# Self-attention, normalisation, shared and routed expert feed-forward, final normalisation

A Trainium2 kernel in raw Bass, and a series of changes to it. Each change is traced through the code, then its result is given.

For each of eight batches the kernel computes attention of 512 tokens by 16 heads. PE forms scores and weighted sums in PSUM, ScalarE takes the exponentials and VectorE does the parts and divisions. The routing of one batch runs beside the attention of the next: VectorE picks eight of 64 experts per token, `post_pos` turns each kept choice into a row of `records`, and the GpSimd queue scatters the token records there with 32 indirect DMAs per batch. When all scatters have landed, 16 steps of four experts each load their 128-slot blocks, run the expert network, and add the weighted rows into the DRAM buffers `sums`; the three buffers are then summed and normalised. Counting semaphores such as `scattered`, `taken`, `weighted` and `added` order the engines and the DMAs.

## The inputs

The reference program's inputs, by name, type and shape:

~~~text
L0_attn_x: float32 [8, 512, 128]
L0_ffn_gate_weight: float32 [64, 128]
L0_ffn_e_bias: float32 [64]
L0_ffn_w1: float32 [64, 64, 128]
L0_ffn_w2: float32 [64, 128, 64]
L0_ffn_w3: float32 [64, 64, 128]
L0_ffn_shared_gate: float32 [128, 128]
L0_ffn_shared_up: float32 [128, 128]
L0_ffn_shared_down: float32 [128, 128]
~~~

## The kernel

This version passes the check below. Parts that the changes do not touch are left out, as marked.

~~~python
from contextlib import ExitStack
import concourse.bass as bass
from concourse import mybir
ALU = mybir.AluOpType
ACT = mybir.ActivationFunctionType
AX = mybir.AxisListType
F32 = mybir.dt.float32
BF16 = mybir.dt.bfloat16
I32 = mybir.dt.int32
U32 = mybir.dt.uint32
P = 128
BATCHES, TOKENS, DIM = 8, 512, 128
HEADS = 16
HD = DIM // HEADS
TILES = TOKENS // P
VCOLS = HD + 1
PARTS = 3
ROWS = 6 * HD
HEAD_ROWS = 64
SHIFT_LIMIT = 60.0
EXPERTS, TOP, GROUPS, TOP_GROUPS = 64, 8, 8, 4
PER_GROUP = EXPERTS // GROUPS
CAP = 128
SLOTS = EXPERTS * CAP
FF = 64
SCALE = 2.5
NORM_EPS = 1e-5
ALL_TOKENS = BATCHES * TOKENS
REC = DIM + EXPERTS + 1
W_COL, TOK_COL = DIM, DIM + EXPERTS
SUMS = 3
ACC_ROWS = ALL_TOKENS + CAP
GROUP_OF = 4
STEPS = EXPERTS // GROUP_OF
BELOW_ALL = -1e30
LARGEST_LOG = 1e19
QUAD = 4
QUADS = HEADS // QUAD
UNITS = 2 * QUADS
SLOTS_PER_BATCH = 2 * UNITS
CHUNKS = 2 * HEADS
BANK = {"mean": 1, "lr0": 0, "lr1": 1, "xt": 0, "gate": 1, "logits": 0, "up": 0, "lr2": 1, "down": 0, "lr3": 1,
        "pos": 0, "lr4": 1, "totals": 0, "lr5": 1, "lr6": 0, "lr7": 1}
SLOT_OF = {"mean": 0, "lr0": 3, "lr1": 4, "xt": 5, "logits": 6, "gate": 6, "up": 7, "lr2": 9, "down": 9, "lr3": 11,
           "pos": 12, "lr4": 13, "totals": 13, "lr5": 14, "lr6": 15, "lr7": 15}
NORM_SLOT, X1T_SLOT, EXP_SLOT, SIGMOID_SLOT = 3, 5, 6, 7
ACT_TAKES = {3: 11, 6: 15}
COPY_SLOT = {0: 7, 1: 10, 2: 14, 3: 2}
TURN_SLOT = {0: 8, 1: 10, 2: 14, 3: 2}
PREP_JOBS = ["mean"] + [f"lr{j}" for j in range(8)]
POST_JOBS = ["xt", "logits", "gate", "up", "down", "pos", "totals"]
WEIGHT_JOBS = EXPERTS // 4 + EXPERTS // 8
PHASES = {"prologue": ["mean"], "first": PREP_JOBS, "mid": list(SLOT_OF), "last": POST_JOBS, "epilogue": POST_JOBS}
RUNS = {"prologue": 1, "first": 1, "mid": BATCHES - 2, "last": 1, "epilogue": 1}
PREP_STEPS = ["high", "rest", "middle", "low", "r24", "r40", "l0", "l24", "l40",
              "square", "norms", "largest", "slow", "neg_small", "shift"]
POST_STEPS = (["y"] + [f"stats{i}" for i in range(4)] + [f"moments{i}" for i in range(4)]
# ... lines 58 to 63 left out
ACT_POST_STEPS = ["log", "rstd0", "exp_gate", "gate_log", "gate_sigmoid"]
SUM_STEPS = ["half", "y"] + [f"stats{i}" for i in range(4)] + [f"moments{i}" for i in range(4)]
SCALE_STEPS = ["minus_mean", "veps", "r2", "vr2", "corr", "rstd", "offset"]
def post_norm_block(nc, x, gate_w, e_bias, w1, w2, w3, s_gate, s_up, s_down, out):
    with ExitStack() as ctx:
        def sb(name, shape, dt=F32):
            return ctx.enter_context(nc.sbuf_tensor(name, shape, dt))
        def psum(name, shape, dt=F32):
            return ctx.enter_context(nc.psum_tensor(name, shape, dt))
        def sem(name):
            return ctx.enter_context(nc.semaphore(name))
        records = nc.dram_tensor("records", (SLOTS, REC), F32, kind="Internal").ap()
        sums = [nc.dram_tensor(f"sums{j}", (ACC_ROWS, DIM), F32, kind="Internal").ap() for j in range(SUMS)]
        ident = sb("ident", [P, P])
        ident_b = sb("ident_b", [P, P], BF16)
        mean_w = sb("mean_w", [P, P])
        before_b = sb("before_b", [P, P], BF16)
        ones_b = sb("ones_b", [P, P], BF16)
        lower = sb("lower", [P, GROUPS, GROUPS])
        slot_base_i = sb("slot_base_i", [P, EXPERTS], I32)
        slot_base = sb("slot_base", [P, EXPERTS])
        token_i = sb("token_i", [P, TILES], I32)
        token = sb("token", [P, TILES])
        eps = sb("eps", [P, 1])
        blank_i = sb("blank_i", [P, 1], I32)
        blank = sb("blank", [P, REC])
        bias = sb("bias", [P, EXPERTS])
        small_w = sb("small_w", [P, 4, P])
        small_T = sb("small_T", [P, 4, P])
        large = sb("large", [P, 2 * EXPERTS * P])
        w13 = large[:, 0:EXPERTS * P].rearrange("p (e c) -> p e c", c=P)
        w2n = sb("w2n", [P, EXPERTS, FF])
        X = sb("X", [P, BATCHES * TILES * DIM])
        V = sb("V", [P, TILES, HEADS, VCOLS])
# ... lines 98 to 101 left out
        largest_all = sb("largest_all", [P, 1])
        slow_flag = sb("slow_flag", [P, BATCHES], I32)
        neg_small = sb("neg_small", [P, 1])
        shift = sb("shift", [P, BATCHES])
        shift_now = sb("shift_now", [P, 1])
        AK = sb("AK", [P, TILES, HEADS, HEAD_ROWS], BF16)
        AQ = sb("AQ", [P, TILES, HEADS, HEAD_ROWS], BF16)
        LR = sb("LR", [P, HEADS // 2, 2, TOKENS], BF16)
        E = large[:, EXPERTS * P:].rearrange("p (u i k t) -> p u i k t", u=2, i=QUAD, k=2)
        OT = sb("OT", [P, TOKENS])
        rden = sb("rden", [P, TILES, QUAD])
        O = sb("O", [P, TILES, DIM])
# ... lines 114 to 159 left out
        Z = sb("Z", [P, BATCHES * TILES * DIM])
# ... lines 161 to 182 left out
        def y(q, i):
            return part(q, 0)[:, i * DIM:(i + 1) * DIM]
        def part(q, j):
            return large[:, (q * SUMS + j) * TILES * DIM:(q * SUMS + j + 1) * TILES * DIM]
        def normed(q):
            return part(q, 1)
        def adds_before(j, s):
            return len(range(j, GROUP_OF * s, SUMS))
        S = psum("S", [P, 4, 512])
        PV = [psum(f"PV{o}", [P, 512]) for o in range(2)]
        M = [psum(f"M{o}", [P, 512]) for o in range(2)]
# ... lines 194 to 215 left out
        pv_recip = sem("pv_recip")
        pv_read = sem("pv_read")
        v_built = sem("v_built")
        shift_taken = sem("shift_taken")
        row_scored = sem("row_scored")
        row_read = sem("row_read")
        row_parts = sem("row_parts")
        post = sem("post")
        act_post = sem("act_post")
        scattered = [sem(f"scattered{k}") for k in range(2)]
        record = sem("record")
        w2_cleared = sem("w2_cleared")
        slots_loaded = [sem(f"slots_loaded{j}") for j in range(4)]
        x_turned = sem("x_turned")
        x_copied = sem("x_copied")
        up_done = sem("up_done")
        exp_up = sem("exp_up")
        silu = sem("silu")
        sigmoid = sem("sigmoid")
        h_turned = sem("h_turned")
        h_copied = sem("h_copied")
        down_done = sem("down_done")
        weighted = sem("weighted")
        taken = sem("taken")
        added = [sem(f"added{j}") for j in range(SUMS)]
        parts_loaded = [sem(f"parts_loaded{q}") for q in range(BATCHES)]
        summed = sem("summed")
        last_scaled = sem("last_scaled")
        normed_done = sem("normed_done")
        act_fin = sem("act_fin")
        stored = sem("stored")
        carrier = sem("carrier")
        block = ctx.enter_context(nc.Block())
        def wait(eng, s, value):
            if isinstance(value, int):
                if value > 0:
                    eng.wait_ge(s, value)
            else:
                eng.wait_ge(s, value)
                eng.sem_inc(carrier, 1)
        class Steps:
            def __init__(self, eng, s, names, base):
                self.eng, self.s, self.names, self.base, self.order = eng, s, names, base, 0
            def step(self, name, ins):
                assert self.names[self.order] == name, (self.names[self.order], name)
                self.order += 1
                ins.then_inc(self.s, 1)
            def after(self, name):
                wait_next(self.eng, self.s, self.base + self.names.index(name) + 1)
            def after_alone(self, name):
                wait(self.eng, self.s, self.base + self.names.index(name) + 1)
        def wait_next(eng, s, value):
            if not isinstance(value, int) or value > 0:
                eng.wait_ge(s, value)
# ... lines 270 to 276 left out
        def job(phase, b, name):
            bank = BANK[name]
            here = [j for j in PHASES[phase] if BANK[j] == bank]
            return bank, jobs_before(phase, b, bank) + here.index(name)
        epilogue_end = [jobs_before("epilogue", 0, o) + sum(BANK[j] == o for j in POST_JOBS) for o in range(2)]
        def prep_at(q, step):
            return q * len(PREP_STEPS) + PREP_STEPS.index(step) + 1
        def post_at(p, step):
            return p * len(POST_STEPS) + POST_STEPS.index(step) + 1
        def act_post_at(p, step):
            return p * len(ACT_POST_STEPS) + ACT_POST_STEPS.index(step) + 1
        def sum_at(q, step):
            return q * len(SUM_STEPS) + SUM_STEPS.index(step) + 1
        def scale_at(q, step):
            return q * len(SCALE_STEPS) + SCALE_STEPS.index(step) + 1
        def tokens_of(t, q, i=0, n=TILES):
            return t[:, bass.ds(q * TILES * DIM + i * DIM, n * DIM)]
        def loads_of(s, u):
            return 4 * (s - u % 4) + 16
        def last_of_all(p):
            return isinstance(p, int) and p == BATCHES - 1
        def record_of(p):
            return recs[p % 2], indices[p % 2]
        def scatters_before(p):
            return 16 * TILES * TOP * (p // 2)
        def iterations(eng, body):
            body("first", 0)
            for b in range(1, BATCHES - 1):
                body("mid", b)
            body("last", BATCHES - 1)
        SETUP = 16
        @block.sync
        def _(sp):
            for q in range(BATCHES):
                if q > 0:
                    sp.wait_ge(x_loaded, 16 * q)
                sp.dma_start(tokens_of(X, q).rearrange("p (i d) -> p i d", i=TILES),
                             x[q].rearrange("(i p) d -> p i d", p=P)).then_inc(x_loaded, 16)
                if q == 0:
                    sp.dma_start(small_w[0:EXPERTS, 0, :], gate_w).then_inc(small_loaded, 16)
                    sp.dma_start(small_w[:, 1, :], s_gate).then_inc(small_loaded, 16)
                    sp.dma_start(small_w[:, 2, :], s_up).then_inc(small_loaded, 16)
                    sp.dma_start(small_w[:, 3, :], s_down).then_inc(small_loaded, 16)
                    sp.dma_start(bias[:, :], e_bias.rearrange("(a e) -> a e", a=1).to_broadcast([P, EXPERTS])
                                 ).then_inc(small_loaded, 16)
            sp.wait_ge(setup, SETUP)
            sp.wait_ge(small_ready, 3)
            sp.dma_start(records.rearrange("(e c) r -> c e r", c=CAP),
                         blank[:, :].unsqueeze(1).to_broadcast([P, EXPERTS, REC])).then_inc(records_blank, 16)
            for j in range(1, SUMS):
                sp.dma_start(sums[j].rearrange("(p r) d -> p r d", p=P),
                             blank[:, 0:DIM].unsqueeze(1).to_broadcast([P, ACC_ROWS // P, DIM])
                             ).then_inc(dram_blank, 16)
            sp.dma_start(sums[0][ALL_TOKENS:ACC_ROWS, :], blank[:, 0:DIM]).then_inc(dram_blank, 16)
            sp.dma_start(w13[0:FF, :, :], w1.rearrange("e f h -> f e h")).then_inc(weights_loaded, 16)
            sp.dma_start(w13[FF:P, :, :], w3.rearrange("e f h -> f e h")).then_inc(weights_loaded, 16)
            sp.dma_start(w2n[:, :, :], w2.rearrange("e h f -> h e f")).then_inc(weights_loaded, 16)
            for q in range(BATCHES):
                bank, n = job("epilogue" if q == BATCHES - 1 else "last" if q == BATCHES - 2 else "mid", q + 1, "down")
                sp.wait_ge(read[bank], n + 1)
                sp.dma_start(sums[0][q * TOKENS:(q + 1) * TOKENS, :].rearrange("(i p) d -> p i d", p=P),
                             tokens_of(Z, q).rearrange("p (i d) -> p i d", i=TILES)).then_inc(dram_blank, 16)
            for k in range(2):
                sp.wait_ge(scattered[k], 16 * BATCHES // 2 * TILES * TOP)
            def load_slots(s, u):
                if not isinstance(s, int) or s >= 4:
                    wait(sp, x_turned, s - 3)
                    wait(sp, taken, s - 3)
                sp.dma_start(slots_in[:, u, :].rearrange("p (i r) -> p i r", i=GROUP_OF),
                             records[bass.ds(s * GROUP_OF * CAP, GROUP_OF * CAP), :].rearrange("(i c) r -> c i r", c=CAP)
                             ).then_inc(slots_loaded[u], 16)
            for s in range(4):
                load_slots(s, s)
            with sp.Fori(1, STEPS // 4) as r:
                for u in range(4):
                    load_slots(4 * r + u, u)
            def load_part(q, j, signal):
                sp.dma_start(part(q, j).rearrange("p (i d) -> p i d", i=TILES),
                             sums[j][q * TOKENS:(q + 1) * TOKENS, :].rearrange("(i p) d -> p i d", p=P)
                             ).then_inc(signal, 16)
            for j in (1, 2, 0):
                sp.wait_ge(added[j], 16 * adds_before(j, STEPS))
                load_part(0, j, parts_loaded[0])
            for q in range(1, BATCHES):
                for j in range(SUMS):
                    load_part(q, j, parts_loaded[q])
            for q in range(BATCHES):
                sp.wait_ge(normed_done, q + 1)
                sp.dma_start(out[q].rearrange("(i p) d -> p i d", p=P),
                             normed(q).rearrange("p (i d) -> p i d", i=TILES)).then_inc(stored, 16)
            sp.wait_ge(stored, 16 * BATCHES)
        @block.gpsimd
        def _(pool):
            last_slot = pool.to_reg(SLOTS - 1)
            last_row = pool.to_reg(ACC_ROWS - 1)
            def fill(t, value):
                nc.gpsimd.memset(t, value).then_inc(setup, 1)
            fill(mean_w[:, :], 1.0 / TOKENS)
            fill(ident[:, :], 0.0)
            fill(ident_b[:, :], 0.0)
            fill(ones_b[:, :], 1.0)
            fill(before_b[:, :], 1.0)
            fill(lower[:, :, :], 1.0)
            fill(AQ[:, :, :, ROWS:HEAD_ROWS], 0.0)
            fill(AK[:, :, :, ROWS:ROWS + PARTS], 1.0)
            fill(AK[:, :, :, ROWS + PARTS:HEAD_ROWS], 0.0)
            fill(V[:, :, :, HD:VCOLS], 1.0)
            fill(count[:, :], 0.0)
            fill(eps[:, :], NORM_EPS)
            fill(blank[:, 0:TOK_COL], 0.0)
            nc.gpsimd.iota(slot_base_i[:, :], [[-CAP, EXPERTS]], base=SLOTS, channel_multiplier=0).then_inc(setup, 1)
            nc.gpsimd.iota(token_i[:, :], [[P, TILES]], base=0, channel_multiplier=1).then_inc(setup, 1)
            nc.gpsimd.iota(blank_i[:, :], [[0, 1]], base=ALL_TOKENS, channel_multiplier=1).then_inc(setup, 1)
            pool.wait_ge(setup, SETUP)
            for t in (ident, ident_b):
                nc.gpsimd.affine_select(out=t[:, :], in_=t[:, :], compare_op=ALU.not_equal, fill=1.0, base=0,
                                        pattern=[[-1, P]], channel_multiplier=1).then_inc(constants, 1)
            nc.gpsimd.affine_select(out=before_b[:, :], in_=before_b[:, :], compare_op=ALU.is_gt, fill=0.0, base=0,
                                    pattern=[[1, P]], channel_multiplier=-1).then_inc(constants, 1)
            nc.gpsimd.affine_select(out=lower[:, :, :], in_=lower[:, :, :], compare_op=ALU.is_gt, fill=0.0, base=0,
                                    pattern=[[1, GROUPS], [-1, GROUPS]], channel_multiplier=0).then_inc(constants, 1)
            def reduce_all(q):
                wait(pool, prep, prep_at(q, "largest"))
                nc.gpsimd.partition_all_reduce(largest_all[:, :], largest[:, :], P, bass.bass_isa.ReduceOp.max
                                               ).then_inc(all_reduced, 1)
            def scatter(p):
                rec, index = record_of(p)
                wait(pool, post, post_at(p, "x1_3"))
                wait(pool, scattered[p % 2], scatters_before(p))
                if not last_of_all(p):
                    nc.gpsimd.tensor_copy(rec[:, :, 0:DIM], x1[:, :, :]).then_inc(record, 1)
                nc.gpsimd.tensor_copy(rec[:, :, TOK_COL], token[:, :]).then_inc(record, 1)
                wait(pool, record, 3 * p + 3)
                nc.gpsimd.tensor_scalar(token[:, :], token[:, :], float(TOKENS), None, ALU.add).then_inc(record, 1)
                wait(pool, record, 3 * p + 4)
                wait(pool, post, post_at(p, "index"))
                for i in range(TILES):
                    for k in range(TOP):
                        pool.indirect_dma_start(
                            records, bass.IndirectOffsetOnAxis(ap=index[:, i * TOP + k:i * TOP + k + 1], axis=0),
                            rec[:, i, :], None, bounds_check=last_slot, oob_is_err=False).then_inc(scattered[p % 2], 16)
            def batch(phase, b):
                if phase != "last":
                    reduce_all(b + 1)
                if phase != "first":
                    scatter(b - 1)
            reduce_all(0)
            pool.wait_ge(records_blank, 16)
            pool.wait_ge(small_ready, 3)
            pool.sem_inc(record, 1)
            iterations(pool, batch)
            scatter(BATCHES - 1)
            pool.wait_ge(dram_blank, 16 * (SUMS + BATCHES))
            def add_rows(s, u):
                wait(pool, weighted, s + 1)
                for i in range(GROUP_OF):
                    n = GROUP_OF * s + i
                    wait(pool, added[n % SUMS], 16 * (n // SUMS))
                    pool.indirect_dma_start(
                        sums[n % SUMS], bass.IndirectOffsetOnAxis(ap=target[:, u, i:i + 1], axis=0),
                        ye[:, u, i, :], None, bounds_check=last_row, oob_is_err=True,
                        compute_op=ALU.add).then_inc(added[n % SUMS], 16)
            for s in range(STEPS):
                add_rows(s, s % 2)
            def scales(q, u):
                g = nc.gpsimd
                t = Steps(pool, last_scaled, SCALE_STEPS, q * len(SCALE_STEPS))
                wait(pool, summed, sum_at(q, "moments3"))
                if q >= 2:
                    wait(pool, normed_done, q - 1)
                    wait(pool, last_scaled, scale_at(q - 2, "offset"))
                t.step("minus_mean", g.tensor_scalar(minus_mean[:, u, :], last_moments[:, u, :, 0], -1.0, None, ALU.mult))
                t.step("veps", g.tensor_scalar(last_veps[:, u, :], last_moments[:, u, :, 1], NORM_EPS, None, ALU.add))
                wait(pool, act_fin, 2 * q + 2)
                t.step("r2", g.tensor_tensor(last_r2[:, u, :], last_rstd0[:, u, :], last_rstd0[:, u, :], ALU.mult))
                t.after("r2")
# ... lines 453 to 462 left out
        def _(pe):
# ... lines 464 to 490 left out
            def xt_copied(phase, b):
                bank, n = job(phase, b, "xt")
                wait_next(pe, read[bank], n + 1)
            def gate(phase, b, p):
                m = begin(phase, b, "gate")
                pe.matmul(M[m][:, :], small_T[:, 1, :], x1T[:, :], start=True, stop=True).then_inc(written[m], 1)
            def logits(phase, b, p):
                xt_copied(phase, b)
# ... lines 499 to 503 left out
            def up(phase, b, p):
                m = begin(phase, b, "up")
                pe.matmul(M[m][:, :], small_T[:, 2, :], x1T[:, :], start=True, stop=True).then_inc(written[m], 1)
            def down(phase, b, p):
                bank, n = job(phase, b, "up")
# ... lines 509 to 590 left out
            def batch(phase, b):
                for o in range(2):
                    wait(pe, read[o], jobs_before(phase, b, o) - 1)
                wait(pe, prep, prep_at(b, "shift"))
                row_maxima(phase, b)
                for slot in range(SLOTS_PER_BATCH):
                    u, half = slot // 2, slot % 2
                    score(b, u, 2 * half)
                    if slot == 0 and "mean" in PHASES[phase]:
                        run_job(phase, b, "mean")
                    if u > 0:
                        weigh(b, u - 1, half)
                    elif phase != "first":
                        weigh(b - 1, UNITS - 1, half)
                    score(b, u, 2 * half + 1)
                    for g in range(QUADS - 1):
                        if slot == TURN_SLOT[g]:
                            turn_quad(b, g)
                    if slot == TURN_SLOT[QUADS - 1] and phase != "first":
                        turn_quad(b - 1, QUADS - 1)
                    for name, at in SLOT_OF.items():
                        if at == slot and name in PHASES[phase] and name != "mean":
                            run_job(phase, b, name)
            pe.wait_ge(setup, 1)
            mean("prologue", 0, 0)
            pe.wait_ge(constants, 4)
            pe.wait_ge(setup, SETUP)
            pe.wait_ge(prep, prep_at(0, "l40"))
            for j in range(HEADS // 2):
# ... lines 620 to 628 left out
            for o in range(2):
                pe.wait_ge(first_taken[o], 4)
            pe.wait_ge(small_ready, 5)
            iterations(pe, batch)
            for half in range(2):
# ... lines 634 to 684 left out
            def step(s, u):
                whole = not isinstance(s, int)
                if whole or s < STEPS:
                    turn_x(s, u)
                if whole or 0 <= s - 1 < STEPS:
                    up_step(s - 1, u - 1)
                if whole or 0 <= s - 2 < STEPS:
                    turn_h(s - 2, u - 2)
                if whole or 0 <= s - 3 < STEPS:
                    if whole or s - 3 >= 2:
                        wait(pe, weighted, s - 4)
                    down_step(s - 3, u - 3)
# ... lines 697 to 704 left out
        def _(act):
            def norm_start(p):
                wait_next(act, post, post_at(p, "moments3"))
                nc.scalar.activation(log_v[:, :], moments[:, :, 1], ACT.Ln, bias=eps[:, :]).then_inc(act_post, 1)
                wait_next(act, act_post, act_post_at(p, "log"))
                nc.scalar.activation(rstd0[:, :], log_v[:, :], ACT.Exp, scale=-0.5).then_inc(act_post, 1)
            def copy_x1T(phase, b):
                bank, n = job(phase, b, "xt")
                wait_next(act, written[bank], n + 1)
                nc.scalar.copy(x1T[:, :], M[bank][:, :]).then_inc(read[bank], 1)
# ... lines 715 to 719 left out
            def exp_gate(phase, b, p):
                bank, n = job(phase, b, "gate")
                wait_next(act, written[bank], n + 1)
                nc.scalar.activation(eg[:, :], M[bank][:, :], ACT.Exp, scale=-1.0).then_inc(act_post, 1)
            def exp_logits(phase, b, p):
                bank, n = job(phase, b, "logits")
                wait_next(act, written[bank], n + 1)
                nc.scalar.activation(el[:, :], M[bank][:, 0:TILES * EXPERTS], ACT.Exp, scale=-1.0
                                     ).then_inc(read[bank], 1)
# ... lines 729 to 740 left out
            def batch(phase, b):
                wait(act, exp_done, b * CHUNKS)
                wait(act, prep, prep_at(b, "shift"))
                nc.scalar.copy(shift_now[:, :], shift[:, bass.ds(b, 1)]).then_inc(shift_taken, 1)
                wait(act, shift_taken, b + 1)
                for slot in range(SLOTS_PER_BATCH):
                    u = slot // 2
                    for i in range(2 * (slot % 2), 2 * (slot % 2) + 2):
                        n = QUAD * u + i
                        if i == 0 and (u >= 2 or not isinstance(b, int) or b > 0):
                            wait(act, unit_weighed, b * UNITS + u - 1)
                        wait_next(act, scored, b * CHUNKS + n + 1)
                        nc.scalar.activation(E[:, u % 2, 2 * (i // 2):2 * (i // 2) + 2, i % 2, :],
                                             S[:, 2 * (n % 2):2 * (n % 2) + 2, :], ACT.Exp,
                                             bias=shift_now[:, :]).then_inc(exp_done, 1)
                        if i % 2 == 0:
                            for g in range(QUADS - 1):
                                if slot == COPY_SLOT[g]:
                                    copy_quad(b, g)
                            if slot == COPY_SLOT[QUADS - 1] and phase != "first":
                                copy_quad(b - 1, QUADS - 1)
                    if slot == 0:
                        wait(act, x_loaded, 16 * (b + 1))
                        if not isinstance(b, int) or b > 0:
                            wait(act, unit_weighed, b * UNITS - 1)
                        build_v(b, 0, HEADS - QUAD)
                    if slot == 2:
                        wait(act, unit_weighed, b * UNITS)
                        build_v(b, HEADS - QUAD, HEADS)
                    if phase != "last":
                        for j, at in ACT_TAKES.items():
                            if slot == at:
                                take_turned(phase, b, j)
                    if phase != "first":
                        if slot == EXP_SLOT:
                            exp_logits(phase, b, b - 1)
                            exp_gate(phase, b, b - 1)
                        if slot == X1T_SLOT:
                            copy_x1T(phase, b)
                        if slot == NORM_SLOT:
                            norm_start(b - 1)
                        if slot == SIGMOID_SLOT:
                            gate_sigmoid(b - 1)
            nc.scalar.preload_act_table_set("natural_log_exp_and_others")
            act.wait_ge(setup, SETUP)
            act.wait_ge(banks_clear, 2)
            for j in range(1, HEADS // 2, 2):
                act.wait_ge(first_turned, j + 1)
                nc.scalar.copy(LR[:, j, :, :].rearrange("p a t -> p (a t)"), S[:, j % 4, :].bitcast(BF16)
                               ).then_inc(first_taken[1], 1)
            iterations(act, batch)
            copy_quad(BATCHES - 1, QUADS - 1)
            norm_start(BATCHES - 1)
            copy_x1T("epilogue", BATCHES)
            act.wait_ge(post, post_at(BATCHES - 1, "x1_3"))
            act.wait_ge(scattered[(BATCHES - 1) % 2], scatters_before(BATCHES - 1))
            nc.scalar.copy(record_of(BATCHES - 1)[0][:, :, 0:DIM], x1[:, :, :]).then_inc(record, 1)
            exp_gate("epilogue", BATCHES, BATCHES - 1)
            exp_logits("epilogue", BATCHES, BATCHES - 1)
            gate_sigmoid(BATCHES - 1)
            for n in range(1, WEIGHT_JOBS, 2):
                act.wait_ge(written[1], epilogue_end[1] + n // 2 + 1)
                if n < EXPERTS // 4:
                    nc.scalar.copy(w13[:, 4 * n:4 * n + 4, :], M[1][:, :].rearrange("p (a c) -> p a c", a=4)
                                   ).then_inc(read[1], 1)
# ... lines 806 to 829 left out
            def step(s, u):
                whole = not isinstance(s, int)
                if whole or s < STEPS:
                    copy_x(s, u)
                if whole or 0 <= s - 1 < STEPS:
                    exp_step(s - 1, u - 1)
                    sigmoid_step(s - 1, u - 1)
# ... lines 837 to 863 left out
        def _(dve):
# ... lines 865 to 882 left out
            def leave(b, g):
# ... lines 884 to 889 left out
                v.tensor_tensor(dst, src[:, :, :, 0:HD], rden[:, :, :].unsqueeze(3).to_broadcast([P, TILES, QUAD, HD]),
                                ALU.mult).then_inc(pv_read, 1)
            def row_maxima(b):
                flag = dve.value_load(slow_flag[0:1, bass.ds(b, 1)], min_val=0, max_val=1)
                with dve.If(flag > 0):
                    for hd in range(HEADS):
                        wait_next(dve, row_scored, b * 24 + hd + 1)
                        v.tensor_reduce(row_max[:, hd, :], S[:, :, :], AX.X, ALU.max, negate=True).then_inc(row_read, 1)
                    wait(dve, row_read, b * 24 + HEADS)
                    wait(dve, row_parts, b * 6)
# ... lines 900 to 916 left out
            def operand(A, lo, hi):
                return A[:, :, :, lo:hi].rearrange("p i h c -> p (i h) c")
# ... lines 919 to 947 left out
                def key_rows(lo, times):
                    return operand(AK, lo * HD, (lo + times) * HD).rearrange("p g (r d) -> p g r d", r=times)
# ... lines 950 to 981 left out
            def post_shared_h(phase, b, p, t):
                wait(dve, act_post, act_post_at(p, "gate_sigmoid"))
                bank, n = job(phase, b, "gate")
                v.tensor_tensor(sg[:, :], M[bank][:, :], eg[:, :], ALU.mult).then_inc(read[bank], 1)
                wait(dve, read[bank], n + 1)
                bank, n = job(phase, b, "up")
                wait_next(dve, written[bank], n + 1)
                v.tensor_tensor(hT[:, :], M[bank][:, :], sg[:, :], ALU.mult).then_inc(read[bank], 1)
            def post_scores(phase, b, p, t):
                bank, n = job(phase, b, "logits")
# ... lines 992 to 1050 left out
            def post_shared_out(phase, b, p):
                bank, n = job(phase, b, "down")
                wait_next(dve, written[bank], n + 1)
                v.tensor_tensor(tokens_of(Z, p), M[bank][:, :], x1[:, :, :].rearrange("p i d -> p (i d)"), ALU.add
                                ).then_inc(read[bank], 1)
            def post_record(p, t):
                ie = lambda a: a[:, :].rearrange("p (i e) -> p i e", i=TILES)
                t.step("wsel", v.tensor_tensor(wsel[:, :], mask[:, :], scores[:, :], ALU.mult))
                t.after("wsel")
                t.step("wsum", v.tensor_reduce(wsum[:, :], ie(wsel), AX.X, ALU.add))
                t.after("wsum")
                t.step("wsum2", v.tensor_scalar(wsum[:, :], wsum[:, :], 1e-20, 1.0 / SCALE, ALU.add, ALU.mult))
                t.after("wsum2")
                t.step("wrec", v.reciprocal(wsum[:, :], wsum[:, :]))
                t.after("wrec")
                rec, _ = record_of(p)
                wait_next(dve, scattered[p % 2], scatters_before(p))
                t.step("recw", v.tensor_tensor(rec[:, :, W_COL:W_COL + EXPERTS], ie(scores),
                                               wsum[:, :].unsqueeze(2).to_broadcast([P, TILES, EXPERTS]), ALU.mult))
            def post_pos(phase, b, p, t):
                bank, n = job(phase, b, "pos")
                ie = lambda a: a[:, :].rearrange("p (i e) -> p i e", i=TILES)
                wait_next(dve, written[bank], n + 1)
                v.tensor_tensor(ie(pos), M[bank][:, 0:TILES * EXPERTS].rearrange("p (i e) -> p i e", i=TILES),
                                count[:, :].unsqueeze(1).to_broadcast([P, TILES, EXPERTS]), ALU.add).then_inc(read[bank], 1)
                wait_next(dve, read[bank], n + 1)
                t.step("kept", v.scalar_tensor_tensor(kept[:, :], pos[:, :], float(CAP), mask[:, :], ALU.is_lt, ALU.mult))
                t.step("room", v.tensor_tensor(ie(key), slot_base[:, :].unsqueeze(1).to_broadcast([P, TILES, EXPERTS]),
                                               ie(pos), ALU.subtract))
                t.after("room")
                t.step("key", v.tensor_tensor(key[:, :], key[:, :], kept[:, :], ALU.mult))
                t.after_alone("key")
                for i in range(TILES):
                    t.step(f"slots{i}", v.max(best[:, i, :], ie(key)[:, i, :]))
                t.after("slots3")
                _, index = record_of(p)
                t.step("index", v.tensor_scalar(index[:, :], best[:, :, :].rearrange("p i k -> p (i k)"), -1.0,
                                                float(SLOTS), ALU.mult, ALU.add))
            def post_totals(phase, b, p):
                bank, n = job(phase, b, "totals")
                wait_next(dve, written[bank], n + 1)
                v.tensor_tensor(count[:, :], M[bank][:, 0:EXPERTS], count[:, :], ALU.add).then_inc(read[bank], 1)
            def batch(phase, b):
                p, q = b - 1, b + 1
                t = Steps(dve, post, POST_STEPS, p * len(POST_STEPS))
                w = Steps(dve, prep, PREP_STEPS, q * len(PREP_STEPS))
                with_post, with_prep = phase != "first", phase != "last"
                row_maxima(b)
                if with_prep:
                    prep_parts(phase, b, q, w.step, w.after)
                    prep_rows(w.step, w.after)
                if with_post:
                    leave(p, QUADS - 1)
                    wait(dve, pv_read, QUADS * b)
                    post_norm(p, t)
                if with_prep:
                    take_turned(phase, b, 0)
                if with_post:
                    post_x1(p, t)
                if with_prep:
                    prep_norms(w.step, w.after)
                    take_turned(phase, b, 1)
                if with_post:
                    post_shared(phase, b, p, t)
                    post_scores(phase, b, p, t)
                    post_shared_h(phase, b, p, t)
                leave(b, 0)
                if with_post:
                    post_groups(p, t)
                if with_prep:
                    take_turned(phase, b, 2)
                if with_post:
                    post_top(p, t)
                    post_shared_out(phase, b, p)
                    post_record(p, t)
                leave(b, 1)
                if with_post:
                    post_pos(phase, b, p, t)
                if with_prep:
                    take_turned(phase, b, 4)
                if with_post:
                    post_totals(phase, b, p)
                if with_prep:
                    take_turned(phase, b, 5)
                    prep_shift(q, w.step, w.after)
                leave(b, 2)
                if with_prep:
                    take_turned(phase, b, 7)
                    assert w.order == len(PREP_STEPS)
                if with_post:
                    assert t.order == len(POST_STEPS)
# ... lines 1142 to 1147 left out
            for j in range(0, HEADS // 2, 2):
                dve.wait_ge(first_turned, j + 1)
                v.tensor_copy(LR[:, j, :, :].rearrange("p a t -> p (a t)"), S[:, j % 4, :].bitcast(BF16)
                              ).then_inc(first_taken[0], 1)
            prep_shift(0, w.step, w.after)
            dve.wait_ge(setup, SETUP)
            dve.wait_ge(constants, 4)
            v.tensor_copy(slot_base[:, :], slot_base_i[:, :]).then_inc(small_ready, 1)
            v.tensor_copy(token[:, :], token_i[:, :]).then_inc(small_ready, 1)
            v.tensor_copy(blank[:, TOK_COL:REC], blank_i[:, :]).then_inc(small_ready, 1)
            dve.wait_ge(small_turned, 1)
            v.tensor_copy(small_T[:, 0, 0:EXPERTS], PV[1][:, 0:EXPERTS]).then_inc(small_ready, 1)
            v.tensor_copy(small_T[:, 1:4, :], PV[1][:, P:4 * P].rearrange("p (a c) -> p a c", a=3)).then_inc(small_ready, 1)
            dve.wait_ge(small_loaded, 16 * 5)
            dve.wait_ge(small_ready, 5)
            iterations(dve, batch)
            p = BATCHES - 1
            t = Steps(dve, post, POST_STEPS, p * len(POST_STEPS))
            leave(p, QUADS - 1)
# ... lines 1167 to 1189 left out
            def add_one(s, u):
                e = eh[:, u % 2, :, :]
                wait_next(dve, exp_up, s + 1)
                v.tensor_scalar(e, e, LARGEST_LOG, 1.0, ALU.min, ALU.add).then_inc(silu, 1)
            def silu_step(s, u):
                up_ = S[:, 2 + u % 2, :].rearrange("p (i c) -> p i c", i=GROUP_OF)
                e = eh[:, u % 2, :, :]
                wait(dve, sigmoid, 2 * s + 2)
                if not isinstance(s, int) or s >= 2:
                    wait_next(dve, h_turned, s - 1)
                v.tensor_tensor(e, up_[:, :, 0:FF], e, ALU.mult).then_inc(silu, 1)
                wait_next(dve, silu, 3 * s + 2)
                v.tensor_tensor(h[:, u % 2, :].rearrange("p (i f) -> p i f", i=GROUP_OF), up_[:, :, FF:2 * FF], e,
                                ALU.mult).then_inc(silu, 1)
            def copy_h(s, u):
                wait(dve, h_turned, s + 1)
                if not isinstance(s, int) or s >= 2:
                    wait_next(dve, down_done, s - 1)
                v.tensor_copy(ehT[:, u % 2, :], PV[u % 2][:, 0:2 * CAP]).then_inc(h_copied, 1)
            def take_weights(s, u):
                wait(dve, slots_loaded[u % 4], loads_of(s, u))
                if not isinstance(s, int) or s >= 4:
                    wait(dve, weighted, s - 3)
                v.tensor_copy(weight[:, u % 4, :], slots_flat[:, bass.ds((u % 4) * GROUP_OF * REC + W_COL + GROUP_OF * s,
                                                                        GROUP_OF, step=REC + 1)])
                v.tensor_copy(number[:, u % 4, :], slots_in[:, u % 4, TOK_COL::REC]).then_inc(taken, 1)
            def weigh_step(s, u):
                wait(dve, down_done, s + 1)
                wait(dve, taken, s + 1)
                if s >= 2:
                    for j in range(SUMS):
                        wait(dve, added[j], 16 * adds_before(j, s - 1))
                v.tensor_copy(target[:, u % 2, :], number[:, u % 4, :])
                for i in range(GROUP_OF):
                    last = v.tensor_scalar(ye[:, u % 2, i, :], M[u % 2][:, i * DIM:(i + 1) * DIM],
                                           weight[:, u % 4, i:i + 1], None, ALU.mult)
                last.then_inc(weighted, 1)
            def step(s, u):
                whole = not isinstance(s, int)
                if whole or s < STEPS:
                    take_weights(s, u)
                if whole or 0 <= s - 1 < STEPS:
                    add_one(s - 1, u - 1)
                if whole or 0 <= s - 2 < STEPS:
                    copy_h(s - 2, u - 2)
                if whole or 0 <= s - 3 < STEPS:
                    weigh_step(s - 3, u - 3)
                if whole or 0 <= s - 1 < STEPS:
                    silu_step(s - 1, u - 1)
# ... lines 1239 to 1256 left out
_INS = ["L0_attn_x", "L0_ffn_gate_weight", "L0_ffn_e_bias", "L0_ffn_w1", "L0_ffn_w2", "L0_ffn_w3",
        "L0_ffn_shared_gate", "L0_ffn_shared_up", "L0_ffn_shared_down"]
def kernel(**inputs):
# ... lines 1260 to 1264 left out
    for name in _INS:
        a = np.ascontiguousarray(inputs[name])
        arrays[f"{name}_dram"] = a
        args.append(nc.dram_tensor(f"{name}_dram", a.shape, mybir.dt.from_np(a.dtype), kind="ExternalInput").ap())
    args.append(nc.dram_tensor("out_dram", (BATCHES, TOKENS, DIM), F32, kind="ExternalOutput").ap())
# ... lines 1270 to 1272 left out
~~~

## The check

Each version is built for the chip and then run in the instruction-level simulator with its race detector on. The run must end, and the outputs must be finite and agree with the reference within bounds. A version can fail by a data race (a PSUM bank conflict among them), a semaphore race, a deadlock, NaN or inf, wrong values, a read of memory that it has not written, or a refusal by the build. The simulator fills memory that was never written with NaN and refuses most reads of bytes that still belong to an earlier tile.

## Change 1, to the kernel above

~~~diff
--- before.py
+++ after.py
@@ -85,7 +85,9 @@
         token_i = sb("token_i", [P, TILES], I32)
         token = sb("token", [P, TILES])
         eps = sb("eps", [P, 1])
-        blank_i = sb("blank_i", [P, 1], I32)
+        unused_i = sb("unused_i", [P, 1], I32)
+        unused = sb("unused", [P, 1])
+        spare = sb("spare", [P, GROUP_OF])
         blank = sb("blank", [P, REC])
         bias = sb("bias", [P, EXPERTS])
         small_w = sb("small_w", [P, 4, P])
@@ -236,6 +238,7 @@
         h_copied = sem("h_copied")
         down_done = sem("down_done")
         weighted = sem("weighted")
+        spared = sem("spared")
         taken = sem("taken")
         added = [sem(f"added{j}") for j in range(SUMS)]
         parts_loaded = [sem(f"parts_loaded{q}") for q in range(BATCHES)]
@@ -383,10 +386,10 @@
             fill(V[:, :, :, HD:VCOLS], 1.0)
             fill(count[:, :], 0.0)
             fill(eps[:, :], NORM_EPS)
-            fill(blank[:, 0:TOK_COL], 0.0)
+            fill(blank[:, :], 0.0)
             nc.gpsimd.iota(slot_base_i[:, :], [[-CAP, EXPERTS]], base=SLOTS, channel_multiplier=0).then_inc(setup, 1)
-            nc.gpsimd.iota(token_i[:, :], [[P, TILES]], base=0, channel_multiplier=1).then_inc(setup, 1)
-            nc.gpsimd.iota(blank_i[:, :], [[0, 1]], base=ALL_TOKENS, channel_multiplier=1).then_inc(setup, 1)
+            nc.gpsimd.iota(token_i[:, :], [[P, TILES]], base=1, channel_multiplier=1).then_inc(setup, 1)
+            nc.gpsimd.iota(unused_i[:, :], [[0, 1]], base=ALL_TOKENS + 1, channel_multiplier=1).then_inc(setup, 1)
             pool.wait_ge(setup, SETUP)
             for t in (ident, ident_b):
                 nc.gpsimd.affine_select(out=t[:, :], in_=t[:, :], compare_op=ALU.not_equal, fill=1.0, base=0,
@@ -414,7 +417,8 @@
                     for k in range(TOP):
                         pool.indirect_dma_start(
                             records, bass.IndirectOffsetOnAxis(ap=index[:, i * TOP + k:i * TOP + k + 1], axis=0),
-                            rec[:, i, :], None, bounds_check=last_slot, oob_is_err=False).then_inc(scattered[p % 2], 16)
+                            rec[:, i, :], None, bounds_check=last_slot, oob_is_err=False,
+                            compute_op=ALU.add).then_inc(scattered[p % 2], 16)
             def batch(phase, b):
                 if phase != "last":
                     reduce_all(b + 1)
@@ -1154,7 +1158,7 @@
             dve.wait_ge(constants, 4)
             v.tensor_copy(slot_base[:, :], slot_base_i[:, :]).then_inc(small_ready, 1)
             v.tensor_copy(token[:, :], token_i[:, :]).then_inc(small_ready, 1)
-            v.tensor_copy(blank[:, TOK_COL:REC], blank_i[:, :]).then_inc(small_ready, 1)
+            v.tensor_copy(unused[:, :], unused_i[:, :]).then_inc(small_ready, 1)
             dve.wait_ge(small_turned, 1)
             v.tensor_copy(small_T[:, 0, 0:EXPERTS], PV[1][:, 0:EXPERTS]).then_inc(small_ready, 1)
             v.tensor_copy(small_T[:, 1:4, :], PV[1][:, P:4 * P].rearrange("p (a c) -> p a c", a=3)).then_inc(small_ready, 1)
@@ -1219,7 +1223,10 @@
                 if s >= 2:
                     for j in range(SUMS):
                         wait(dve, added[j], 16 * adds_before(j, s - 1))
-                v.tensor_copy(target[:, u % 2, :], number[:, u % 4, :])
+                v.tensor_scalar(spare[:, :], number[:, u % 4, :], 0.0, unused[:, 0:1], ALU.is_equal, ALU.mult
+                                ).then_inc(spared, 1)
+                wait(dve, spared, s + 1)
+                v.scalar_tensor_tensor(target[:, u % 2, :], number[:, u % 4, :], -1.0, spare[:, :], ALU.add, ALU.add)
                 for i in range(GROUP_OF):
                     last = v.tensor_scalar(ye[:, u % 2, i, :], M[u % 2][:, i * DIM:(i + 1) * DIM],
                                            weight[:, u % 4, i:i + 1], None, ALU.mult)
~~~

The change makes `scatter` add records onto zeroed rows of `records`, numbers tokens from one, and has `weigh_step` derive `target` through a new buffer `spare`. Two things are to be checked: whether each read of `spare` has finished before the next step's `tensor_scalar` overwrites it, and whether accumulating scatters into `records` that can be in flight together are free of conflicting accesses.

In `weigh_step` the `tensor_scalar` that writes `spare` adds one to `spared`, and `wait(dve, spared, s + 1)` places that write before the `scalar_tensor_tensor` that reads it. The reading instruction increments nothing. While `take_weights` or `silu_step` runs between two weigh steps, its waits on `weighted` or `silu` cover the read. With `STEPS` = 16, `step` at 17 ends with `weigh_step` 14, and `step` at 18 holds only `weigh_step` 15.

The waits there are `down_done` 16, `taken` 16 and `added[j]` at `16 * adds_before(j, 14)`. Those adds reach step 13; `down_step` 15 waited for `weighted` 14, again step 13; take 15 was issued before weigh 14. Step 15 overwrites `spare` with no wait covering step 14's read. Four `ye` writes lie between them on VectorE's strict FIFO queue, so a chip is unlikely to be harmed; the check's ordering rule is broken.

For the scatters, `index` gives each kept assignment its own row, and Pool waits for `records_blank` 16 first. The data race is on `spare`.

Verdict: it fails with a data race.

Result: the version failed with a data race.

~~~text
RaceCondition: Single-core race (core 0)
WRITE(spare) without proper synchronization with prior op READ(spare) which is DVE instruction #996, but this WRITE is only synchronized with DVE instructions through #995.
Prior Instruction I-8673 : DVE TensorScalarPtr wait:S[spared]>=15 out=[dt.uint32@target_set:[[8, 128], [1, 4]]] in=[dt.float32@number_set+8:[[16, 128], [1, 4]], -1, dt.float32@spare_set:[[4, 128], [1, 4]]] op0=AluOpType.add reverse0=False op1=AluOpType.add reverse1=False apply_transpose=False is_tensor_scalar_addr=False is_scalar_tensor_tensor=True is_tensor_tensor_scan=False negate_second_output=False 
[cut]
~~~

## Change 2, to the kernel above

~~~diff
--- before.py
+++ after.py
@@ -85,7 +85,9 @@
         token_i = sb("token_i", [P, TILES], I32)
         token = sb("token", [P, TILES])
         eps = sb("eps", [P, 1])
-        blank_i = sb("blank_i", [P, 1], I32)
+        unused_i = sb("unused_i", [P, 1], I32)
+        unused = sb("unused", [P, 1])
+        spare = sb("spare", [P, GROUP_OF])
         blank = sb("blank", [P, REC])
         bias = sb("bias", [P, EXPERTS])
         small_w = sb("small_w", [P, 4, P])
@@ -236,6 +238,7 @@
         h_copied = sem("h_copied")
         down_done = sem("down_done")
         weighted = sem("weighted")
+        spared = sem("spared")
         taken = sem("taken")
         added = [sem(f"added{j}") for j in range(SUMS)]
         parts_loaded = [sem(f"parts_loaded{q}") for q in range(BATCHES)]
@@ -383,10 +386,10 @@
             fill(V[:, :, :, HD:VCOLS], 1.0)
             fill(count[:, :], 0.0)
             fill(eps[:, :], NORM_EPS)
-            fill(blank[:, 0:TOK_COL], 0.0)
+            fill(blank[:, :], 0.0)
             nc.gpsimd.iota(slot_base_i[:, :], [[-CAP, EXPERTS]], base=SLOTS, channel_multiplier=0).then_inc(setup, 1)
-            nc.gpsimd.iota(token_i[:, :], [[P, TILES]], base=0, channel_multiplier=1).then_inc(setup, 1)
-            nc.gpsimd.iota(blank_i[:, :], [[0, 1]], base=ALL_TOKENS, channel_multiplier=1).then_inc(setup, 1)
+            nc.gpsimd.iota(token_i[:, :], [[P, TILES]], base=1, channel_multiplier=1).then_inc(setup, 1)
+            nc.gpsimd.iota(unused_i[:, :], [[0, 1]], base=ALL_TOKENS + 1, channel_multiplier=1).then_inc(setup, 1)
             pool.wait_ge(setup, SETUP)
             for t in (ident, ident_b):
                 nc.gpsimd.affine_select(out=t[:, :], in_=t[:, :], compare_op=ALU.not_equal, fill=1.0, base=0,
@@ -414,7 +417,8 @@
                     for k in range(TOP):
                         pool.indirect_dma_start(
                             records, bass.IndirectOffsetOnAxis(ap=index[:, i * TOP + k:i * TOP + k + 1], axis=0),
-                            rec[:, i, :], None, bounds_check=last_slot, oob_is_err=False).then_inc(scattered[p % 2], 16)
+                            rec[:, i, :], None, bounds_check=last_slot, oob_is_err=False,
+                            compute_op=ALU.add).then_inc(scattered[p % 2], 16)
             def batch(phase, b):
                 if phase != "last":
                     reduce_all(b + 1)
@@ -1154,7 +1158,7 @@
             dve.wait_ge(constants, 4)
             v.tensor_copy(slot_base[:, :], slot_base_i[:, :]).then_inc(small_ready, 1)
             v.tensor_copy(token[:, :], token_i[:, :]).then_inc(small_ready, 1)
-            v.tensor_copy(blank[:, TOK_COL:REC], blank_i[:, :]).then_inc(small_ready, 1)
+            v.tensor_copy(unused[:, :], unused_i[:, :]).then_inc(small_ready, 1)
             dve.wait_ge(small_turned, 1)
             v.tensor_copy(small_T[:, 0, 0:EXPERTS], PV[1][:, 0:EXPERTS]).then_inc(small_ready, 1)
             v.tensor_copy(small_T[:, 1:4, :], PV[1][:, P:4 * P].rearrange("p (a c) -> p a c", a=3)).then_inc(small_ready, 1)
@@ -1219,7 +1223,12 @@
                 if s >= 2:
                     for j in range(SUMS):
                         wait(dve, added[j], 16 * adds_before(j, s - 1))
-                v.tensor_copy(target[:, u % 2, :], number[:, u % 4, :])
+                wait(dve, spared, 2 * s)
+                v.tensor_scalar(spare[:, :], number[:, u % 4, :], 0.0, unused[:, 0:1], ALU.is_equal, ALU.mult
+                                ).then_inc(spared, 1)
+                wait(dve, spared, 2 * s + 1)
+                v.scalar_tensor_tensor(target[:, u % 2, :], number[:, u % 4, :], -1.0, spare[:, :], ALU.add, ALU.add
+                                       ).then_inc(spared, 1)
                 for i in range(GROUP_OF):
                     last = v.tensor_scalar(ye[:, u % 2, i, :], M[u % 2][:, i * DIM:(i + 1) * DIM],
                                            weight[:, u % 4, i:i + 1], None, ALU.mult)
~~~

The change makes `scatter` add records onto zeroed rows of `records`, numbers tokens from one, and has `weigh_step` compute `target` through `spare`, with two `spared` increments per step. Two things are to be checked: whether accumulating scatters into `records` that can be in flight together are free of conflicting accesses, and whether the `spared` waits order every write and read of `spare`.

`scatter` issues `TILES * TOP` = 32 accumulating DMAs per batch with no wait between them, and each reads and rewrites the rows named in `index`. A kept assignment has `pos` below 128 and gets row `CAP * e + pos`; `post_pos` adds `count` to the place within the batch from PE's `pos` job, and `post_totals` advances `count`, so a place in an expert is given once. An assignment without a slot has key 0 and index 8192, above `last_slot` = 8191, and is skipped. No two scatters share a row, `records_blank` 16 precedes them all, and SP loads only after 2048 on both `scattered`.

Each weigh step adds two to `spared`. The wait at `2 * s` means that the read in step s - 1 has completed, so `spare` may be overwritten; the wait at `2 * s + 1` means that the new `spare` is written before `scalar_tensor_tensor` reads it. A stored token n + 1 gives target n. An empty slot gives 0 - 1 + 4097 + c = 4096 + c, at most 4223, which is `ACC_ROWS - 1`. Every access is ordered.

Verdict: it passes the check.

Result: the version passed the check.

## Change 3, to the kernel above

~~~diff
--- before.py
+++ after.py
@@ -222,7 +222,7 @@
         row_parts = sem("row_parts")
         post = sem("post")
         act_post = sem("act_post")
-        scattered = [sem(f"scattered{k}") for k in range(2)]
+        scattered = [[sem(f"scattered{k}_{t}") for t in range(2)] for k in range(2)]
         record = sem("record")
         w2_cleared = sem("w2_cleared")
         slots_loaded = [sem(f"slots_loaded{j}") for j in range(4)]
@@ -298,7 +298,7 @@
         def record_of(p):
             return recs[p % 2], indices[p % 2]
         def scatters_before(p):
-            return 16 * TILES * TOP * (p // 2)
+            return 16 * TILES * TOP // 2 * (p // 2)
         def iterations(eng, body):
             body("first", 0)
             for b in range(1, BATCHES - 1):
@@ -337,7 +337,8 @@
                 sp.dma_start(sums[0][q * TOKENS:(q + 1) * TOKENS, :].rearrange("(i p) d -> p i d", p=P),
                              tokens_of(Z, q).rearrange("p (i d) -> p i d", i=TILES)).then_inc(dram_blank, 16)
             for k in range(2):
-                sp.wait_ge(scattered[k], 16 * BATCHES // 2 * TILES * TOP)
+                for t in range(2):
+                    sp.wait_ge(scattered[k][t], 16 * BATCHES // 2 * TILES * TOP // 2)
             def load_slots(s, u):
                 if not isinstance(s, int) or s >= 4:
                     wait(sp, x_turned, s - 3)
@@ -402,7 +403,8 @@
             def scatter(p):
                 rec, index = record_of(p)
                 wait(pool, post, post_at(p, "x1_3"))
-                wait(pool, scattered[p % 2], scatters_before(p))
+                for t in range(2):
+                    wait(pool, scattered[p % 2][t], scatters_before(p))
                 if not last_of_all(p):
                     nc.gpsimd.tensor_copy(rec[:, :, 0:DIM], x1[:, :, :]).then_inc(record, 1)
                 nc.gpsimd.tensor_copy(rec[:, :, TOK_COL], token[:, :]).then_inc(record, 1)
@@ -412,9 +414,11 @@
                 wait(pool, post, post_at(p, "index"))
                 for i in range(TILES):
                     for k in range(TOP):
+                        landed = scattered[p % 2][k % 2]
+                        wait(pool, landed, scatters_before(p) + 16 * ((i * TOP + k) // 2))
                         pool.indirect_dma_start(
                             records, bass.IndirectOffsetOnAxis(ap=index[:, i * TOP + k:i * TOP + k + 1], axis=0),
-                            rec[:, i, :], None, bounds_check=last_slot, oob_is_err=False).then_inc(scattered[p % 2], 16)
+                            rec[:, i, :], None, bounds_check=last_slot, oob_is_err=False).then_inc(landed, 16)
             def batch(phase, b):
                 if phase != "last":
                     reduce_all(b + 1)
@@ -793,7 +797,8 @@
             norm_start(BATCHES - 1)
             copy_x1T("epilogue", BATCHES)
             act.wait_ge(post, post_at(BATCHES - 1, "x1_3"))
-            act.wait_ge(scattered[(BATCHES - 1) % 2], scatters_before(BATCHES - 1))
+            for t in range(2):
+                act.wait_ge(scattered[(BATCHES - 1) % 2][t], scatters_before(BATCHES - 1))
             nc.scalar.copy(record_of(BATCHES - 1)[0][:, :, 0:DIM], x1[:, :, :]).then_inc(record, 1)
             exp_gate("epilogue", BATCHES, BATCHES - 1)
             exp_logits("epilogue", BATCHES, BATCHES - 1)
@@ -1064,7 +1069,8 @@
                 t.step("wrec", v.reciprocal(wsum[:, :], wsum[:, :]))
                 t.after("wrec")
                 rec, _ = record_of(p)
-                wait_next(dve, scattered[p % 2], scatters_before(p))
+                for way in range(2):
+                    wait_next(dve, scattered[p % 2][way], scatters_before(p))
                 t.step("recw", v.tensor_tensor(rec[:, :, W_COL:W_COL + EXPERTS], ie(scores),
                                                wsum[:, :].unsqueeze(2).to_broadcast([P, TILES, EXPERTS]), ALU.mult))
             def post_pos(phase, b, p, t):
~~~

The change splits each `scattered` semaphore in two by the parity of `k` and makes each scatter wait for earlier scatters counted on its own semaphore. Two things are to be checked: whether each wait value in `scatter` equals the increments that earlier scatters give that semaphore, and whether every rewrite of `recs` and the first `load_slots` wait for the full counts of both halves.

A batch issues 4 * 8 = 32 scatters. Number `i * TOP + k` = m uses the half `k % 2`, which is the parity of m because `TOP` is even. Exactly m // 2 earlier scatters of the batch share that half, each adding 16, and each of the p // 2 earlier batches of the same parity added 16 * 16 = 256. `scatters_before(p)` is 256 * (p // 2), so the wait equals the increments already issued on that semaphore. It needs no later DMA, so it cannot deadlock, and one scatter of each half may be in flight.

The record buffer of batch p was last read by the scatters of batch p - 2. Pool before its copies, VectorE before `recw`, and ScalarE before the last batch's copy each loop over both halves at `scatters_before(p)`, so all 32 have landed. `index` is rewritten in `post_pos`, after the VectorE wait in `post_record`. Before the first `load_slots`, SP waits for 1024 on all four semaphores, which is four batches of 256. Every reader sees complete records.

Verdict: it passes the check.

Result: the version passed the check.

## Change 4, on top of change 3

~~~diff
--- before.py
+++ after.py
@@ -368,7 +368,7 @@
             sp.wait_ge(stored, 16 * BATCHES)
         @block.gpsimd
         def _(pool):
-            last_slot = pool.to_reg(SLOTS - 1)
+            last_slot = pool.to_reg(SLOTS)
             last_row = pool.to_reg(ACC_ROWS - 1)
             def fill(t, value):
                 nc.gpsimd.memset(t, value).then_inc(setup, 1)
~~~

The change raises the bound register `last_slot`, which `scatter` passes as `bounds_check`, from `SLOTS - 1` to `SLOTS`. Two things are to be checked: whether every row number that `last_slot` admits lies inside `records`, and whether the entries of `index` that `post_pos` computes for assignments without a slot still leave all memory that is read later unchanged.

`records` is declared with `SLOTS` = 64 * 128 = 8192 rows, numbered 0 to 8191. `scatter` passes `bounds_check=last_slot, oob_is_err=False`, so an entry is skipped only when it exceeds `last_slot`. In the version it starts from the limit was 8191 and an entry of 8192 was skipped. The register now holds 8192, so that entry is admitted although row 8192 begins just past the end of `records`.

`post_pos` multiplies `key` by `kept`, which is 0 when `pos` reaches `CAP`, and computes `index` as `SLOTS` minus the key. An assignment without a slot therefore has index exactly 8192. There are 4096 * 8 = 32768 assignments for 8192 slots, so at least 24576 carry it. The first scatter holding one writes `REC` = 193 values behind the tensor, into memory that is not part of `records`. The two halves of `scattered` would also let two scatters hit that place unordered, but this needs a second scatter; the access out of bounds already occurs in the first.

Verdict: it reads memory that it has not written, or goes out of bounds.

Result: the version read memory that it had not written, or went out of bounds.

~~~text
IndexError: indirect indices [8192] address outside the 1581056-element indirect tensor and the bounds check lets them through
~~~
